# A change to a kernel

A Trainium2 kernel in raw Bass. Each change is traced through the code before it is run; then its result is given, and at the end why.

## The inputs

From the reference program:

~~~python
kernel_name = 'mk_flamingo_gated_d1_seqx_r4_59b707'
~~~

The reference program's inputs, by name, type and shape:

~~~text
x: float32 [4, 512, 256]
ctx_1024: float32 [4, 512, 256]
g_xattn: float32 [1]
g_ffn: float32 [1]
L0_xattn_wq: float32 [256, 256]
L0_xattn_bq: float32 [256]
L0_xattn_wk: float32 [256, 256]
L0_xattn_bk: float32 [256]
L0_xattn_wv: float32 [256, 256]
L0_xattn_bv: float32 [256]
L0_ffn_Wq: float32 [256, 256]
L0_ffn_Wk_c: float32 [256, 64]
L0_ffn_Wv_c: float32 [256, 64]
L0_ffn_Wk: float32 [64, 256]
L0_ffn_Wv: float32 [64, 256]
L0_ffn_Wo: float32 [256, 256]
L0_ffn_W_shared_in: float32 [256, 1024]
L0_ffn_W_shared_out: float32 [512, 256]
L0_ffn_W1_shared: float32 [256, 1024]
L0_ffn_W2_experts: float32 [8, 512, 256]
L0_ffn_Wg_gate: float32 [256, 2]
L0_ffn_We_gate: float32 [256, 8]
L0_ffn_group_bias: float32 [2]
L0_ffn_expert_bias: float32 [8]
L0_ffn_norm1_w: float32 [256]
L0_ffn_norm2_w: float32 [256]
~~~

## The kernel

This version passes the check below. Parts that the changes do not touch are left out, as marked.

~~~python
from contextlib import ExitStack
import numpy as np
import concourse.bass as bass
from concourse import mybir
F32 = mybir.dt.float32
BF16 = mybir.dt.bfloat16
I32 = mybir.dt.int32
U32 = mybir.dt.uint32
ALU = mybir.AluOpType
ACT = mybir.ActivationFunctionType
AX = mybir.AxisListType
P = 128
HG = 4
NTERM = 6
NPART = 3
# ... lines 16 to 25 left out
        eng.wait_ge(sem, value)
def flamingo_block(nc, x, ctx_in, g_xattn, g_ffn, wq, bq, wk, bk, wv, bv,
                   f_wq, f_wkc, f_wvc, f_wk, f_wv, f_wo, f_in, f_out, f_w1, f_w2,
                   f_gg, f_ge, f_gb, f_eb, n1, n2, rope, out):
    B, L, D = x.shape
    NH = 16
    DH = D // NH
    TT = L // P
    CT = D // P
    NG = NH // HG
    HID = f_out.shape[0]
    HT = HID // P
    NE = f_w2.shape[0]
    NGRP = f_gg.shape[1]
    EPG = NE // NGRP
    NR = NGRP + NE
    NT = B * TT
# ... lines 43 to 49 stand in the diff
    PAIRS = NH * TT // 2
    UNITS = NH * TT
    STEPS = UNITS // NG
    KTS = NG * TT
    SCR = [16 * 5, 16 * 3]
    SC = 1.0 / float(DH) ** 0.5
    VM = DH + 1
    assert (B, L, D, DH, CT, TT, DC, EPG) == (4, 512, 256, 16, 2, 4, 64, 4)
    INST = [("c", 0), ("c", 1), ("c", 2), ("c", 3), ("s", 0), ("s", 1), ("s", 2), ("s", 3)]
    NI = len(INST)
    GROUPS = NI * NG
    N_PAIRS = NI * PAIRS
    N_RING = N_PAIRS + GROUPS
    OWNER = {"c": "A" * 8 + "VV", "s": "AA" + "VV" + "A" + "VV" + "AA", "fa": "AA" + "VV"}
    HOOKS = {}
    for n in range(NI):
        m = n + 1
# ... lines 67 to 111 left out
    assert sorted(BORDERS) == sorted((c_, lane) for lane in range(2) for c_ in STARTS[lane][1:])
    COPIES = list(dict.fromkeys(c_ for c_, _ in BORDERS))
    ETILES = []
    def take_end(name, tiles, who):
        ETILES.extend((name, t, who) for t in tiles)
    NETT = 2 * HT
    LAST = [("turn", 0), ("nets", 0, 0, 2), ("fa",), ("turn", 1), ("nets", 0, 2, 4), ("fo",), ("router", 0), ("turn", 2),
            ("nets", 0, 4, 6), ("router", 1), ("nets", 0, 6, NETT), ("router", 2), ("turn", 3), ("nets", 1, 0, 2),
            ("router", 3), ("nets", 1, 2, NETT), ("nets", 2, 0, 4), ("totals",),
            ("nets", 2, 4, NETT), ("places",), ("nets", 3, 0, NETT), ("fout", 0), ("fout", 1), ("sorted", 0),
            ("fout", 2), ("routed", 0, 0, 6), ("sorted", 1), ("routed", 0, 6, NETT), ("fout", 3)]
    for b_ in range(1, B):
        if b_ + 1 < B:
            LAST += [("routed", b_, 0, 6), ("sorted", b_ + 1), ("routed", b_, 6, NETT)]
# ... lines 126 to 128 left out
    for name_, *at_ in LAST:
        if name_ in ("turn", "sorted"):
# ... lines 131 to 147 left out
    EAT = {(name, t): k for k, (name, t, _) in enumerate(ETILES)}
    def end_bank(name, t):
        return ps[:, END_BANKS[EAT[name, t] % 8], :]
    def end_emptied(name, t):
        k = EAT[name, t]
# ... lines 153 to 155 left out
    with es:
        def sb(name, shape, dt):
            return es.enter_context(nc.sbuf_tensor(name, shape, dt))
        def sem(name):
            return es.enter_context(nc.semaphore(name))
# ... lines 161 to 165 left out
        fin = sb("fin", [P, 2, CT, 2 * HID], F32)
        fout = sb("fout", [P, HT, D], F32)
        fg = sb("fg", [P, CT, NR], F32)
        bqk = sb("bqk", [P, 2, CT], F32)
        bv_bc = sb("bv_bc", [P, D], F32)
        n1_bc = sb("n1_bc", [P, D], F32)
        n2_bc = sb("n2_bc", [P, D], F32)
        gb_bc = sb("gb_bc", [P, NR], F32)
        gates = sb("gates", [P, 2], F32)
        tg = sb("tg", [P, 2], F32)
        rope_sb = sb("rope_sb", [P, 2, L], F32)
        identf = sb("identf", [P, P], F32)
        identb = sb("identb", [P, P], BF16)
        rank0 = sb("rank0", [P, 1, NGRP, EPG], F32)
        before_ = sb("before", [P, P], F32)
        ones = sb("ones", [P, P], F32)
        upto = sb("upto", [NT * NCLS // 2, 2, NT * NCLS + NCLS], F32)
# ... lines 183 to 191 stand in the diff
        sas = hS[:, 12:16].rearrange("p t c j -> p (t c j)").rearrange("p (a t n) -> p a t n", a=2, t=TT)
        sa = [sas[:, i] for i in range(2)]
        nT = sb("nT", [P, CT, L], F32)
        cT = sb("cT", [P, CT, L], F32)
        qk = [sb(f"qk{i}", [P, 2, L], F32) for i in range(2)]
        hT = sb("hT", [P, HT, L], F32)
        rb = [hT[:, 2 * X:2 * X + 2, :] for X in range(2)]
        mix = sb("mix", [P, NPART * 2 * L + 2 * TT * NH * VM], F32)
        pp = mix[:, 0:NPART * 2 * L].bitcast(BF16).rearrange("p (x r o l) -> p x r o l", x=2, r=NPART, o=2)
# ... lines 201 to 207 stand in the diff
        ks = stacks[0:KROWS, 1]
        oT = sb("oT", [P, L], F32)
        negm = sb("negm", [P, 2, TT, HG], F32)
        m2 = sb("m2", [P, 2, TT, MPART, HG], BF16)
        mTs = sb("mTs", [MPART * HG, 2, L], BF16)
        rec = sb("rec", [P, TT, HG], F32)
        NORMS = ["x", "x1", "y", "out"]
        NN = len(NORMS)
        bst = sb("bst", [P, NN, TT, 6], F32)
        mean = sb("mean", [P, TT], F32)
        mdif = sb("mdif", [P, TT], F32)
        nvar = sb("nvar", [P, TT], F32)
        scale_ = sb("scale", [P, 2 * NN, TT], F32)
        shift_ = sb("shift", [P, 2 * NN, TT], F32)
        mhalf = sb("mhalf", [P, TT], F32)
        th = [qk[k // 2][:, k % 2, :] for k in range(4)]
# ... lines 224 to 226 left out
        ostage = hT[:].rearrange("p k (u c) -> p (k u) c", u=2)
        hb = [t_.rearrange("p (c j) -> p c j", c=HT) for t_ in th]
# ... lines 229 to 242 left out
        oh = sb("oh", [P, NT * NCLS + NCLS], F32)
        tmp = sb("tmp", [P, 4 * NT * NCLS], F32)
        totb = sb("totb", [NT * NCLS // 2, 2, P], F32)
        placef = sb("placef", [P, NT], F32)
        place = sb("place", [P, NT], U32)
        bs = sb("bs", [P, NCLS], F32)
        btile = sb("btile", [P, NCLS], I32)
        leq = sb("leq", [P, NT, NCLS], F32)
        rbe = sb("rbe", [P, 4, NT], F32)
        ebase = sb("ebase", [P, 2, NT], I32)
        wb = sb("wb", [P, NT, 2], F32)
        wrest = sb("wrest", [P, NT, 2], F32)
        wsel = sb("wsel", [P, 2, 8], F32)
        tok = sb("tok", [P, NT], U32)
        ssq = sb("ssq", [P, NT], F32)
        rs = sb("rs", [P, NT], F32)
        ps = es.enter_context(nc.psum_tensor("ps", [P, 8, L], F32))
# ... lines 260 to 266 stand in the diff
        s_w2 = sem("expert_weights_loaded")
        s_ws = sem("small_weights_loaded")
        s_wn = sem("xattn_weights_loaded")
        s_id = sem("identity_steps")
        s_wt = sem("weight_transposed")
        s_wtd = sem("weight_copied")
        s_set = sem("setup_done")
        s_tg = sem("gate_tanh")
        s_ldx = [sem(f"x_loaded{i}") for i in range(B)]
        s_ldc = sem("ctx_loaded")
        s_src = sem("normed_ready")
        s_tf = sem("stage_tile_full")
        s_tv = sem("stage_tile_emptied_by_dve")
        s_ta = sem("stage_tile_emptied_by_act")
        s_p0 = [sem(f"first_part_ready{i}") for i in range(2)]
        s_r0 = [sem(f"first_rest_ready{i}") for i in range(2)]
        s_p1 = [sem(f"second_part_ready{i}") for i in range(2)]
# ... lines 284 to 296 left out
        s_mts = sem("turned_maximum_copied")
        s_mrow = sem("maximum_rows")
        s_sT = sem("score_full")
        s_exp = sem("exp_done")
        s_pv = sem("value_product")
        s_oc = sem("value_copied")
        s_sa = sem("self_attention_ready")
        s_xr = sem("block_normed")
        s_ef = sem("end_tile_full")
        s_ea = sem("end_tile_emptied_by_act")
        s_ev = sem("end_tile_emptied_by_dve")
        s_th = sem("tanh_ready")
        s_zr = sem("router_shifted")
        s_ez = sem("router_exp")
        s_cst = sem("sort_constants_ready")
        s_oh = sem("classes_ready")
        s_tot = sem("class_totals_ready")
# ... lines 314 to 320 stand in the diff
        s_ssh = sem("sorted_shared_loaded")
        s_hb = sem("border_tile_copied")
        s_ss = sem("squares_summed")
        s_rs = sem("result_scale_ready")
        s_fin = sem("result_ready")
        s_st = [sem(f"result_stored{i}") for i in range(8)]
        s_dve = sem("dve_chain")
        s_ini = sem("dve_setup_chain")
        s_one = sem("ones_ready")
        block = es.enter_context(nc.Block())
        turned, taken = [], LEAD
        for gi_ in range(GROUPS):
            for s_ in range(STEPS):
                taken += s_ % 2 and (gi_ * STEPS + s_) // 2 + LEAD < N_PAIRS
                if s_ == AT_HEADS and gi_ > 0:
                    taken += 1
                    turned.append(taken)
        assert taken + 1 == N_RING
        class Ring:
            n = 0
            def take(self):
                self.n += 1
                return self.n - 1, 2 + 2 * ((self.n - 1) % 2)
        GATES = [(name, b_, p_) for name in ("nets", "routed") for b_ in range(B) for p_ in range(HT)]
        def gate_done(k):
            name, b, p = GATES[k]
            return end_emptied(f"{name}{b}", 2 * p + 1)[1]
        def gate_half(k):
            name, b, p = GATES[k]
            return end_emptied(f"{name}{b}", 2 * p)[1]
        BORDER_USED = {c_: EAT["borders", j_ // 2] + 1 for j_, (c_, _) in enumerate(BORDERS)}
        N_CST = 13 + 3 * (len(STARTS[0]) + len(STARTS[1]))
        def group_inst(gi):
            return INST[gi // NG]
# ... lines 355 to 361 stand in the diff
            for s_, d_ in ((src[0], wq), (src[1], wk), (sa[0], wv)):
                sp.dma_start(s_[:, 0:CT, :], d_.rearrange("(o p) c -> p o c", p=P)).then_inc(s_wn, 16)
            load_ctx(0)
            load_x(1)
            small = (
                *((bqk[:, X, o:o + 1], b_.rearrange("(h o d) -> o d h", h=NH, o=2)[o]) for X, b_ in ((0, bq), (1, bk)) for o in range(2)),
                (bv_bc[:], bv.unsqueeze(0).to_broadcast([P, D])),
                (gates[:, 0:1], g_xattn.unsqueeze(0).to_broadcast([P, 1])),
                (gates[:, 1:2], g_ffn.unsqueeze(0).to_broadcast([P, 1])),
                (n2_bc[:], n2.unsqueeze(0).to_broadcast([P, D])),
                (hT[:, 0, :].rearrange("p (k n) -> p k n", k=CT), f_wq.rearrange("(k p) n -> p k n", p=P)),
                (hT[0:DC, 1, 0:D], f_wk),
            )
            assert len(small) == N_SMALL
            for d_, s_ in small:
                sp.dma_start(d_, s_, allow_slow_non_contiguous=True).then_inc(s_ws, 16)
            large = [
# ... lines 379 to 390 left out
            for d_, s_ in large:
                sp.dma_start(d_, s_).then_inc(s_w, 16)
            def next_ctx(b):
                m = INST.index(("c", b - 1))
                sp.wait_ge(s_ta, EMPTIED["proj", m, 3][1])
                load_ctx(b)
            next_ctx(1)
            def stack(n):
                par = n % 2
                for g in range(NG):
                    ge(sp, s_stk[g], (n - 1) * 64)
                def put(X, part, ready):
                    sp.wait_ge(ready[X], n + 1)
                    p_ = parts[X][:, part]
                    if X or Q_PART.count(part) == 1:
                        d_ = (scrk[par, part] if X else scrq[par, Q_PART.index(part)]).rearrange("(o p) t -> p o t", p=P)
                        sp.dma_start(d_, p_).then_inc(s_scr[X], 16)
# ... lines 408 to 410 left out
                    for o in range(2):
                        d_ = scrq[par, r:r + c, o * P:(o + 1) * P].rearrange("r p t -> p r t")
                        sp.dma_start(d_, p_[:, o, :].unsqueeze(1).to_broadcast([P, c, L])).then_inc(s_scr[0], 16)
# ... lines 414 to 416 left out
                for X in range(2):
                    sp.wait_ge(s_scr[X], (n + 1) * SCR[X])
                for g in range(NG):
                    ge(sp, s_sT, ((n - 1) * NG + g + 1) * STEPS)
# ... lines 421 to 423 left out
                    sp.dma_start(qs[0:STK, g], heads(scrq, NTERM)).then_inc(s_stk[g], 16)
                    row = 0
                    for terms in range(NPART, 0, -1):
                        sp.dma_start(ks[row:row + terms * DH, g], heads(scrk, terms)).then_inc(s_stk[g], 16)
# ... lines 428 to 434 left out
            stack(0)
            stack(1)
            next_ctx(2)
            load_x(2)
            load_x(3)
            for n in range(2, NI):
                stack(n)
                if n - 2 < N_LATE:
                    d_, s_ = late[n - 2]
                    sp.dma_start(d_, s_).then_inc(s_wl, 16)
                if INST[n] == ("c", 2):
                    next_ctx(3)
            sp.wait_ge(s_sT, NI * UNITS)
            for e in range(NE):
                sp.dma_start(w2[:, :, e, :], f_w2[e].rearrange("(k p) n -> p k n", p=P)).then_inc(s_w2, 16)
            def tiles_of(scr, b):
# ... lines 451 to 460 stand in the diff
                sp.dma_start(src[b], tiles_of(scrs, b)).then_inc(s_ssh, 16)
        @block.gpsimd
        def _(pool):
            k = [0]
            def link(ins):
                k[0] += 1
                ins.then_inc(s_pool, 1)
                pool.wait_ge(s_pool, k[0])
            pool.memset(identf[:], 0.0).then_inc(s_id, 1)
            pool.memset(identb[:], 0.0).then_inc(s_id, 1)
            pool.wait_ge(s_id, 2)
            for m in (identf, identb):
                pool.affine_select(out=m[:], in_=m[:], compare_op=ALU.not_equal, fill=1.0, base=0,
                                   pattern=[[-1, P]], channel_multiplier=1).then_inc(s_id, 1)
            link(pool.memset(mhalf[:], -0.5))
            def row_scale(b, kind):
                e = NORMS.index(kind)
                layer = kind in ("x", "x1")
                st = bst[:, e]
                sc = scale_[:, 2 * e + b % 2]
                pool.wait_ge(s_bst[kind], b + 1)
                pool.tensor_tensor(mdif[:], st[:, :, 1], st[:, :, 4], ALU.subtract)
                pool.tensor_tensor(mean[:], st[:, :, 1], st[:, :, 4], ALU.add)
                link(pool.tensor_tensor(nvar[:], st[:, :, 2], st[:, :, 5], ALU.add))
                pool.tensor_tensor(mdif[:], mdif[:], mdif[:], ALU.mult)
                pool.tensor_scalar(mean[:], mean[:], -0.5, None, ALU.mult)
                link(pool.tensor_scalar(nvar[:], nvar[:], 1.0 / D, 1e-5 if layer else 1e-6, ALU.mult, ALU.add))
                link(pool.tensor_scalar(mdif[:], mdif[:], 0.25, None, ALU.mult))
                link(pool.tensor_tensor(nvar[:], nvar[:], mdif[:], ALU.add))
                if not layer:
                    link(pool.tensor_tensor(mdif[:], mean[:], mean[:], ALU.mult))
                    link(pool.tensor_tensor(nvar[:], nvar[:], mdif[:], ALU.add))
                link(pool.tensor_tensor(sc, nvar[:], mhalf[:], ALU.pow))
                if layer:
                    link(pool.tensor_tensor(shift_[:, 2 * e + b % 2], mean[:], sc, ALU.mult))
                pool.sem_inc(s_ny[kind], 1)
# ... lines 497 to 505 left out
            def add_heads(b, g):
                xs = xin[b][:, :, g * HG * DH:(g + 1) * HG * DH]
# ... lines 508 to 510 left out
                link(pool.tensor_scalar(heads, heads, tg[:, 0:1], None, ALU.mult))
                link(pool.tensor_tensor(xs, xs, heads, ALU.add))
                if g == NG - 1:
                    pool.sem_inc(s_x1, 1)
            def stats(m):
                kind, b = INST[m]
                row_scale(b, "x" if kind == "c" else "x1")
            def constants():
                cells = NT * NCLS
                half = cells // 2
                pool.memset(before_[:], 1.0).then_inc(s_cst, 1)
                pool.memset(ones[:], 1.0).then_inc(s_cst, 1)
                pool.memset(upto[:], 1.0).then_inc(s_cst, 1)
                pool.wait_ge(s_cst, 3)
                pool.affine_select(out=before_[:], in_=before_[:], compare_op=ALU.is_gt, fill=0.0, base=0,
                                   pattern=[[1, P]], channel_multiplier=-1).then_inc(s_cst, 1)
                for i in range(2):
                    pool.affine_select(out=upto[:, i, 0:cells], in_=upto[:, i, 0:cells], compare_op=ALU.is_gt, fill=0.0,
                                       base=-half * i, pattern=[[1, cells]], channel_multiplier=-1).then_inc(s_cst, 1)
                    pool.affine_select(out=upto[:, i, cells:], in_=upto[:, i, cells:], compare_op=ALU.is_gt, fill=0.0,
                                       base=-half * i, pattern=[[NT, NCLS]], channel_multiplier=-1).then_inc(s_cst, 1)
                pool.iota(tstart[:], pattern=[[P, NT]], base=0, channel_multiplier=0,
                          allow_small_or_imprecise_dtypes=True).then_inc(s_cst, 1)
                pool.iota(runno[:], pattern=[[1, 8]], base=1, channel_multiplier=0,
# ... lines 535 to 541 stand in the diff
                    e = 0
                    for r, c in enumerate(STARTS[lane]):
                        end = STARTS[lane][r + 1] if r + 1 < len(STARTS[lane]) else NCLS
                        pool.memset(tabs[:, lane, c:c + 1], 1.0).then_inc(s_cst, 1)
                        pool.memset(tabs[:, 4 + lane, c:end], float(r + 1)).then_inc(s_cst, 1)
                        pool.memset(tabs[:, 2 + lane, c:c + 1], float(CLASSES[c][lane] - e)).then_inc(s_cst, 1)
                        e = CLASSES[c][lane]
            stats(0)
            stats(1)
            pool.memset(stacks[96:P, 1], 1.0).then_inc(s_one, 1)
            pool.wait_ge(s_one, 1)
            split(1)
            constants()
            for n in range(NI):
                for g in range(NG):
                    gi = n * NG + g
                    for s in range(STEPS):
                        if s == AT_HEADS and gi > 0 and group_inst(gi - 1)[0] == "c":
                            add_heads(group_inst(gi - 1)[1], (gi - 1) % NG)
                        for stage, m in HOOKS.get((n, g, s), []):
                            if stage == "stats":
                                stats(m)
                            elif stage == "proj":
                                split(m)
                            elif stage == "fa":
                                row_scale(m, "y")
            row_scale(B - 1, "y")
            def spread(dst, tile, source, done):
                pool.indirect_dma_start(dst[:], bass.IndirectOffsetOnAxis(ap=place[:, tile:tile + 1], axis=0), source, None).then_inc(done, 16)
            pool.wait_ge(s_plc, 1)
            for t in range(NT):
                spread(scrf, t, rows[:, t, :], s_scf)
            for b in range(B):
                for j in range(b * TT // 2, (b + 1) * TT // 2):
# ... lines 576 to 584 stand in the diff
                pool.tensor_tensor(rs[:, t:t + 1], rs[:, t:t + 1], mhalf[:, 0:1], ALU.pow).then_inc(s_rs, 1)
            outs = out.rearrange("b l c -> (b l) c")
            def store(t):
                pool.wait_ge(s_fin, t + 1)
                pool.indirect_dma_start(outs, bass.IndirectOffsetOnAxis(ap=tok[:, t:t + 1], axis=0),
                                        ostage[:, t % 8, :], None).then_inc(s_st[t % 8], 16)
            for t in range(NT):
                if t == NT - 1:
                    store(t - 1)
                result_scale(t)
                if 0 < t < NT - 1:
                    store(t - 1)
            store(NT - 1)
            for a in range(8):
                pool.wait_ge(s_st[a], 16 * NT // 8)
        @block.scalar
        def _(act):
# ... lines 602 to 618 left out
            def normalise(m, half):
                kind, b = INST[m]
                norm = "x" if kind == "c" else "x1"
                e = 2 * NORMS.index(norm) + b % 2
                act.wait_ge(s_ny[norm], b + 1)
                for tt in (2 * half, 2 * half + 1):
                    last = nc.scalar.activation(src[b][:, tt, :], xin[b][:, tt, :], ACT.Identity,
# ... lines 626 to 663 left out
            def project(m):
                kind = INST[m][0]
                for t in range(len(OWNER[kind])):
                    (cross_tile if kind == "c" else self_tile)(m, t)
# ... lines 668 to 709 left out
            def end_full(name, t):
                act.wait_ge(s_ef, EAT[name, t] + 1)
# ... lines 712 to 725 left out
            for name, *at in LAST:
                if name in ("turn", "sorted"):
                    end_turn(name, *at)
                elif name in ("nets", "routed"):
                    for p in range(HT):
                        if at[1] <= 2 * p < at[2]:
                            tanh((B * (name == "routed") + at[0]) * HT + p, name, at[0], p)
# ... lines 733 to 741 left out
            act.wait_ge(s_ev, gate_done(2 * B * HT - 1))
            for j, c in enumerate(COPIES):
                if j >= 4:
                    act.wait_ge(s_ef, BORDER_USED[COPIES[j - 4]])
# ... lines 746 to 748 left out
        def _(dve):
            k = [0]
            def mark(ins):
                k[0] += 1
                ins.then_inc(s_dve, 1)
            def settle():
                dve.wait_ge(s_dve, k[0])
            def link(ins):
                mark(ins)
                settle()
            def ready(s):
                settle()
# ... lines 761 to 768 left out
            def setup():
# ... lines 770 to 780 left out
                V.tensor_scalar(n2_bc[:], n2_bc[:], tg[:, 1:2], None, ALU.mult).then_inc(s_ini, 1)
# ... lines 782 to 787 left out
            def statistics(b, kind, t):
                ge(dve, s_ny[kind], b)
                for tt in range(TT):
                    mark(V.bn_stats(bst[:, NORMS.index(kind), tt, :], t[:, tt, :]))
                ready(s_bst[kind])
            def scaled(b, kind, dst, t, w):
                e = 2 * NORMS.index(kind) + b % 2
                dve.wait_ge(s_ny[kind], b + 1)
                for tt in range(TT):
                    mark(V.scalar_tensor_tensor(out=dst[:, tt, :], in0=t[:, tt, :], scalar=scale_[:, e, tt:tt + 1], in1=w[:],
                                                op0=ALU.mult, op1=ALU.mult))
                settle()
            def stats(m):
                kind, b = INST[m]
                if kind == "c":
                    dve.wait_ge(s_ldx[b], 16)
                else:
                    dve.wait_ge(s_x1, b + 1)
                statistics(b, "x" if kind == "c" else "x1", xin[b])
# ... lines 807 to 818 left out
            def cross_values(m):
                ge(dve, s_pv, (m - 1) * KTS)
                for h in range(TT // 2):
                    v = full(("proj", m, 8 + h)).rearrange("p (t h d) -> p t h d", t=2, h=NH)
                    for t in range(2):
                        ins = V.tensor_tensor(vp[m % 2][:, 2 * h + t, :, 0:DH], v[:, t],
                                              bv_bc[:].rearrange("p (h d) -> p h d", h=NH), ALU.add)
                        if t:
                            ins.then_inc(s_tv, 1)
                        else:
                            mark(ins)
                dve.wait_ge(s_tv, EMPTIED["proj", m, 9][1])
                ready(s_vp)
            def rotate(m, X):
# ... lines 833 to 835 left out
                mark(V.tensor_tensor(qk[X][:, 0, :], e, rope_sb[:, 0, :], ALU.mult))
                V.tensor_tensor(qk[X][:, 1, :], e, rope_sb[:, 1, :], ALU.mult).then_inc(s_tv, 1)
                o = full(("proj", m, t + 1))
                mark(V.scalar_tensor_tensor(out=rb[X][:, 0, :], in0=o, scalar=-1.0, in1=rope_sb[:, 1, :],
                                            op0=ALU.mult, op1=ALU.mult))
                V.tensor_tensor(rb[X][:, 1, :], o, rope_sb[:, 0, :], ALU.mult).then_inc(s_tv, 1)
                settle()
                dve.wait_ge(s_tv, EMPTIED["proj", m, t + 1][1])
                link(V.tensor_tensor(qk[X][:], qk[X][:], rb[X], ALU.add))
# ... lines 845 to 856 left out
            def add_tile(y, h, tile):
                yy = y[:, 2 * h:2 * h + 2, :]
                return V.tensor_tensor(yy, yy, tile.rearrange("p (t n) -> p t n", t=2), ALU.add)
            def self_output(b):
                for h in range(TT // 2):
                    add_tile(src[b], h, full(("fa", b, CT + h))).then_inc(s_tv, 1)
                dve.wait_ge(s_tv, EMPTIED["fa", b, 3][1])
                statistics(b, "y", src[b])
            def norm_y(b):
                scaled(b, "y", src[b], src[b], n1_bc)
                dve.sem_inc(s_xr, 1)
            ring = Ring()
            def row_max(q):
# ... lines 870 to 875 left out
                if p + 1 == PAIRS // NG:
# ... lines 877 to 879 left out
                    mark(V.tensor_tensor(o[:, :, 1, :], m, o[:, :, 0, :], ALU.subtract))
                    ready(s_m2)
            def heads_out(gi):
                kind, b = group_inst(gi)
                g = gi % NG
                c, bank = ring.take()
                if kind == "c" and g == 0:
# ... lines 887 to 890 left out
                V.tensor_tensor(sa[b % 2][:, :, g * HG * DH:(g + 1) * HG * DH].rearrange("p t (h d) -> p t h d", h=HG),
                                o[:, :, :, 0:DH], rec[:].unsqueeze(3).to_broadcast([P, TT, HG, DH]), ALU.mult).then_inc(s_re, 1)
                dve.wait_ge(s_re, c + 1)
                if kind == "c":
# ... lines 895 to 926 left out
            def end_full(name, t):
                dve.wait_ge(s_ef, EAT[name, t] + 1)
# ... lines 929 to 934 left out
            def route_logits(b):
                logits = end_full(f"router{b}", 0)[:, 0:TT * 16].rearrange("p (t n) -> p t n", t=TT)[:, :, 0:NR]
                V.tensor_tensor(lg[:, b * TT:(b + 1) * TT, :], logits, gb_bc[:].unsqueeze(1).to_broadcast([P, TT, NR]),
                                ALU.add).then_inc(s_ev, 1)
            def route_shift():
                end_settle(f"router{B - 1}", 0)
                mark(V.tensor_tensor(gmx[:], lg[:, :, 0:1], lg[:, :, 1:2], ALU.max))
                link(V.tensor_reduce(emx[:], el, AX.X, ALU.max))
                mark(V.tensor_tensor(zr[:, :, 0:NGRP], lg[:, :, 0:NGRP], gmx[:].to_broadcast([P, NT, NGRP]), ALU.subtract))
                mark(V.tensor_tensor(zr[:, :, NGRP:NR].rearrange("p t (g e) -> p t g e", g=NGRP), el,
                                     emx[:].unsqueeze(3).to_broadcast([P, NT, NGRP, EPG]), ALU.subtract))
                ready(s_zr)
            def route_group():
                dve.wait_ge(s_ez, 1)
                mark(V.tensor_reduce(esum[:], ee, AX.X, ALU.add))
                mark(V.tensor_tensor(gsum[:], ez[:, :, 0:1], ez[:, :, 1:2], ALU.add))
                mark(V.tensor_tensor(gtop[:], ez[:, :, 0:1], ez[:, :, 1:2], ALU.max))
                mark(V.tensor_tensor(gm[:, :, 1:2], ez[:, :, 1:2], ez[:, :, 0:1], ALU.is_gt))
                link(V.tensor_copy(rank[:], rank0[:].to_broadcast([P, NT, NGRP, EPG])))
                mark(V.reciprocal(esum[:], esum[:]))
                mark(V.reciprocal(gsum[:], gsum[:]))
                link(V.tensor_scalar(gm[:, :, 0:1], gm[:, :, 1:2], -1.0, 1.0, ALU.mult, ALU.add))
                mark(V.tensor_tensor(gtop[:], gtop[:], gsum[:], ALU.mult))
                link(V.tensor_tensor(gsel[:], gm[:], esum[:], ALU.mult))
                link(V.tensor_tensor(gsel[:], gsel[:], gtop[:].to_broadcast([P, NT, NGRP]), ALU.mult))
            def route_rank(d):
                link(V.tensor_tensor(cmp[:, :, :, 0:EPG - d], ee[:, :, :, d:EPG], ee[:, :, :, 0:EPG - d], ALU.is_gt))
                link(V.tensor_tensor(rank[:, :, :, 0:EPG - d], rank[:, :, :, 0:EPG - d], cmp[:, :, :, 0:EPG - d], ALU.add))
                link(V.tensor_tensor(rank[:, :, :, d:EPG], rank[:, :, :, d:EPG], cmp[:, :, :, 0:EPG - d], ALU.subtract))
            def route_weights():
                link(V.tensor_scalar(rank[:], rank[:], 1.5, None, ALU.is_lt))
                mark(V.tensor_tensor(cmp[:], rank[:], gm[:].unsqueeze(3).to_broadcast([P, NT, NGRP, EPG]), ALU.mult))
                link(V.tensor_tensor(we[:], rank[:], ee, ALU.mult))
                link(V.tensor_tensor(we[:], we[:], gsel[:].unsqueeze(3).to_broadcast([P, NT, NGRP, EPG]), ALU.mult))
            def classes():
                for j, (x0, x1) in enumerate(ORDER):
                    mark(V.tensor_tensor(ohc[:, j::NPAIR, :].rearrange("p g t -> p t g"), cmp[:, :, :, x0], cmp[:, :, :, x1], ALU.mult))
                ready(s_oh)
            def lanes():
                one, three, a, b = (wab[:, i] for i in range(4))
                mark(V.tensor_tensor(one, we[:, :, :, 1], rank[:, :, :, 0], ALU.mult))
                link(V.tensor_tensor(three, we[:, :, :, 3], rank[:, :, :, 2], ALU.mult))
                mark(V.tensor_tensor(a, we[:, :, :, 1], one, ALU.subtract))
                link(V.tensor_tensor(b, we[:, :, :, 3], three, ALU.subtract))
                mark(V.tensor_tensor(a, a, three, ALU.add))
                link(V.tensor_tensor(b, b, one, ALU.add))
                mark(V.tensor_tensor(a, a, we[:, :, :, 0], ALU.add))
                link(V.tensor_tensor(b, b, we[:, :, :, 2], ALU.add))
                mark(V.tensor_tensor(rows[:, :, D], a[:, :, 0], a[:, :, 1], ALU.add))
                mark(V.tensor_tensor(rows[:, :, D + 1], b[:, :, 0], b[:, :, 1], ALU.add))
            def run_numbers():
                dve.wait_ge(s_cst, N_CST)
                n = 2 * NCLS * NT
                t = tmp[:, 0:n].rearrange("p (x c t) -> p x c t", x=2, c=NCLS)
                link(V.tensor_tensor(t, ohc.unsqueeze(1).to_broadcast([P, 2, NCLS, NT]),
                                     tabs[:, 4:6, :].unsqueeze(3).to_broadcast([P, 2, NCLS, NT]), ALU.mult))
                link(V.tensor_reduce(rows[:, :, D + 2:D + 4].rearrange("p t x -> p x t"), t.rearrange("p x c t -> p x t c"), AX.X, ALU.add))
# ... lines 992 to 996 left out
            def places():
                o = end_full("places", 0)
                t = tmp[:, 0:NCLS * NT].rearrange("p (c t) -> p c t", c=NCLS)
                link(V.tensor_tensor(t, ohc, o[:, 0:NCLS * NT].rearrange("p (c t) -> p c t", c=NCLS), ALU.mult))
                link(V.tensor_reduce(placef[:], t.rearrange("p c t -> p t c"), AX.X, ALU.add))
                mark(V.tensor_copy(place[:], placef[:]))
                V.tensor_copy(bs[:], o[:, NCLS * NT:NCLS * NT + NCLS]).then_inc(s_ev, 1)
                ready(s_plc)
            def runs():
# ... lines 1006 to 1010 left out
                mark(V.tensor_tensor(t, leq[:].unsqueeze(1).to_broadcast([P, 4, NT, NCLS]),
                                     tabs[:, 0:4, :].unsqueeze(2).to_broadcast([P, 4, NT, NCLS]), ALU.mult))
                link(V.tensor_copy(btile[:], bs[:]))
                mark(V.tensor_reduce(rbe[:], t, AX.X, ALU.add))
                link(V.tensor_scalar(btile[:], btile[:], 7, None, ALU.logical_shift_right))
                mark(V.tensor_copy(ebase[:], rbe[:, 2:4, :]))
                ready(s_run)
            def sorted_weights():
                for b in range(B):
                    dve.wait_ge(s_srt[b], 16)
                wv, rn = srows[:, :, D:D + 2], srows[:, :, D + 2:D + 4]
                mark(V.tensor_copy(tok[:], srows[:, :, D + 4]))
                link(V.tensor_tensor(wb[:], rn, rbe[:, 0:2, :].rearrange("p x t -> p t x"), ALU.is_equal))
                link(V.tensor_tensor(wb[:], wb[:], wv, ALU.mult))
                link(V.tensor_tensor(wrest[:], wv, wb[:], ALU.subtract))
                for lane in range(2):
                    t = tmp[:, 0:8 * NT].rearrange("p (r t) -> p r t", r=8)
                    link(V.tensor_tensor(t, rn[:, :, lane].unsqueeze(1).to_broadcast([P, 8, NT]),
# ... lines 1029 to 1039 stand in the diff
                if k:
                    dve.wait_ge(s_ev, gate_done(k - 1))
                V.scalar_tensor_tensor(out=uu[:, k % 2, :], in0=th[k % 4], scalar=1.0, in1=end_full(f"{name}{b}", 2 * p),
                                       op0=ALU.add, op1=ALU.mult).then_inc(s_ev, 1)
                end_settle(f"{name}{b}", 2 * p)
                V.scalar_tensor_tensor(out=hS[:, b * TT:(b + 1) * TT, p, :], in0=uu[:, k % 2, :].rearrange("p (t j) -> p t j", t=TT),
                                       scalar=0.5, in1=end_full(f"{name}{b}", 2 * p + 1).rearrange("p (t j) -> p t j", t=TT),
                                       op0=ALU.mult, op1=ALU.mult).then_inc(s_ev, 1)
            def border(j):
                r = end_full("borders", j)
                for i in range(2):
                    c, lane = BORDERS[2 * j + i]
                    at = dve.value_load(btile[0:1, c:c + 1], min_val=0, max_val=NT - 1)
                    y = srows[:, bass.ds(at, 1), 0:D].rearrange("p o c -> p (o c)")
                    x = RUN[lane][c] - 1
                    ins = V.scalar_tensor_tensor(out=y, in0=r[:, i * D:(i + 1) * D], scalar=wsel[:, lane, x:x + 1], in1=y,
                                                 op0=ALU.mult, op1=ALU.add)
                    if i:
                        ins.then_inc(s_ev, 1)
                        end_settle("borders", j)
                    else:
                        link(ins)
            def base(t):
                r = end_full("base", t)
                y = srows[:, t, 0:D]
                link(V.scalar_tensor_tensor(out=y, in0=r[:, 0:D], scalar=wb[:, t, 0:1], in1=y, op0=ALU.mult, op1=ALU.add))
                V.scalar_tensor_tensor(out=y, in0=r[:, D:2 * D], scalar=wb[:, t, 1:2], in1=y, op0=ALU.mult, op1=ALU.add).then_inc(s_ev, 1)
                end_settle("base", t)
            def squares(t):
                y = srows[:, t, 0:D]
# ... lines 1070 to 1086 stand in the diff
            for h in range(TT // 2):
                add_tile(src[B - 1], h, end_full("fo", h)).then_inc(s_ev, 1)
            end_settle("fo", 1)
            statistics(B - 1, "y", src[B - 1])
            route_logits(0)
            gate(2)
            route_logits(1)
            norm_y(B - 1)
            gate(3)
            route_logits(2)
            gate(4)
            route_logits(B - 1)
            route_shift()
            gate(5)
            route_group()
            route_rank(1)
            gate(6)
            route_rank(2)
            route_rank(3)
            route_weights()
            gate(7)
            classes()
            lanes()
            gate(8)
            run_numbers()
            gate(9)
            totals()
            gate(10)
            gate(11)
            places()
            for k_ in range(12, 16):
                gate(k_)
            runs()
            for k_ in range(16, 2 * B * HT):
# ... lines 1121 to 1131 stand in the diff
            squares(0)
            for t in range(1, NT):
                if t == NT - 1:
                    finish(t - 1)
                base(t)
                squares(t)
                if t < NT - 1:
                    finish(t - 1)
            finish(NT - 1)
        @block.tensor
        def _(pe):
            MM, TR = nc.tensor.matmul, nc.tensor.transpose
            pe.wait_ge(s_id, 4)
            pe.wait_ge(s_wn, 48)
            for j, w in enumerate((src[0], src[1], sa[0])):
                for c in range(CT):
                    for o in range(CT):
# ... lines 1149 to 1174 left out
            def row_tile(o, h, w, r, rows):
                for t in range(2):
                    tt = 2 * h + t
                    last = product(o[:, t * D:(t + 1) * D], [(w[:, c, tt * P:(tt + 1) * P], r[:, c, :]) for c in range(rows)])
                return last
            def cross_tile(m, t):
                b = INST[m][1]
                o = take(("proj", m, t))
                if t < CT:
                    if t == 0:
                        pe.wait_ge(s_src, 2 * (m + 1))
                    last = turn(o, src[b], t)
# ... lines 1187 to 1200 left out
            def self_tile(m, t):
                b = INST[m][1]
                o = take(("proj", m, t))
                if t < CT:
# ... lines 1205 to 1207 left out
                    last = turn(o, src[b], t)
# ... lines 1209 to 1226 left out
            def project(m):
                kind = INST[m][0]
                for t in range(len(OWNER[kind])):
                    (cross_tile if kind == "c" else self_tile)(m, t)
# ... lines 1231 to 1320 left out
            def end_take(name, t):
                k = ends[0]
                ends[0] += 1
                assert EAT[name, t] == k
# ... lines 1325 to 1333 left out
            def end_turn(b):
                pe.wait_ge(s_xr, b + 1)
                for c in range(CT):
                    turn(end_take(f"turn{b}", c), src[b], c).then_inc(s_ef, 1)
            def sorted_turn(b):
                pe.wait_ge(s_srt[b], 16)
                for c in range(CT):
                    turn(end_take(f"sorted{b}", c), srows[:, b * TT:(b + 1) * TT, :], c).then_inc(s_ef, 1)
            def router(b):
                o = end_take(f"router{b}", 0)
                end_empty(EAT[f"turn{b}", CT - 1])
                for tt in range(TT):
                    last = product(o[:, tt * 16:tt * 16 + NR], [(xT[b][:, c, tt * P:(tt + 1) * P], fg[:, c, :]) for c in range(CT)])
                last.then_inc(s_ef, 1)
            def nets(b, tiles, name="nets"):
                for t in tiles:
# ... lines 1350 to 1352 left out
                    if t == 0:
                        end_empty(EAT[f"sorted{b}" if name == "routed" else f"turn{b}", CT - 1])
                    product(o, [(fin[:, int(name == "routed"), c, f:f + P], xT[b][:, c, :]) for c in range(CT)]).then_inc(s_ef, 1)
            HALF = NT * NCLS // 2
            def self_turn():
                pe.wait_ge(s_sa, B)
                for c in range(CT):
                    turn(end_take("fa", c), sa[(B - 1) % 2], c).then_inc(s_ef, 1)
            def self_output_end():
                for h in range(TT // 2):
                    o = end_take("fo", h)
                    if h == 0:
                        end_empty(EAT["fa", CT - 1])
                    row_tile(o, h, nT, fo, CT).then_inc(s_ef, 1)
            def totals():
                o = end_take("totals", 0)
                pe.wait_ge(s_oh, 1)
                pe.wait_ge(s_cst, N_CST)
                for i in range(2):
                    last = MM(o[0:HALF, i * P:(i + 1) * P], oh[:, i * HALF:(i + 1) * HALF], ones[:], start=True, stop=True)
                last.then_inc(s_ef, 1)
            def places():
                o = end_take("places", 0)
                pe.wait_ge(s_tot, 1)
                product(o[:, 0:NT * NCLS + NCLS], [(before_[:], oh[:])] + [(totb[:, i], upto[:, i]) for i in range(2)]).then_inc(s_ef, 1)
            def shared_output(b):
                for h in range(TT // 2):
                    o = end_take(f"fout{b}", h)
                    if h == 0:
                        end_empty(EAT[f"nets{b}", NETT - 1])
                    for t in range(2):
                        last = product(o[:, t * D:(t + 1) * D], [(hS[:, b * TT + 2 * h + t, c, :], fout[:, c, :]) for c in range(HT)])
                    last.then_inc(s_ef, 1)
            def borders():
                for j in range(len(BORDERS) // 2):
                    o = end_take("borders", j)
                    for i in range(2):
# ... lines 1390 to 1392 left out
                        last = product(o[:, i * D:(i + 1) * D], [(hb[at % 4][:, k, :], w2[:, k, CLASSES[c][lane], :]) for k in range(HT)])
                    last.then_inc(s_ef, 1)
            def base(t):
                if t == 0:
                    pe.wait_ge(s_w2, 16 * NE)
                    pe.wait_ge(s_run, 1)
                    end_empty(EAT[f"routed{B - 1}", NETT - 1])
                o = end_take("base", t)
                for lane in range(2):
                    e = pe.value_load(ebase[0:1, lane, t:t + 1], min_val=0, max_val=NE - 1)
                    last = product(o[:, lane * D:(lane + 1) * D],
                                   [(hS[:, t, k, :], w2[:, k, bass.ds(e, 1), :].rearrange("p o n -> p (o n)")) for k in range(HT)])
                last.then_inc(s_ef, 1)
            pe.wait_ge(s_wl, 16 * N_LATE)
            for name, *at in LAST:
# ... lines 1408 to 1423 left out
                elif name == "sorted":
# ... lines 1425 to 1442 left out
def kernel(**inputs):
# ... lines 1444 to 1448 left out
    B, L, D = given["x"].shape
    given["rope"] = rope_table(L, 16, 16)
    for name, a in given.items():
        arrays[f"in_{name}_dram"] = a
        args.append(nc.dram_tensor(f"in_{name}_dram", a.shape, mybir.dt.from_np(a.dtype), kind="ExternalInput").ap())
    args.append(nc.dram_tensor("out_dram", (B, L, D), F32, kind="ExternalOutput").ap())
# ... lines 1455 to 1457 left out
~~~

## The check

Each version is built for the chip and then run in the instruction-level simulator with its race detector on. The run must end, and the outputs must be finite and agree with the reference within bounds. A version can fail by a data race, a semaphore race, a deadlock, NaN or inf, wrong values, a read of memory that it has not written, or a refusal by the build. The simulator fills memory that was never written with NaN and refuses most reads of bytes that still belong to an earlier tile.

## Change 1, to the kernel above

~~~diff
--- before.py
+++ after.py
@@ -43,7 +43,8 @@
     NPAIR = EPG * (EPG - 1) // 2
     NCLS = NGRP * NPAIR
     NSTAGE = 4
-    ROW = D + 8
+    META = D + 8
+    ROW = META + D
     DC = f_wkc.shape[1]
     STK = NTERM * DH
     KROWS = STK + MPART
@@ -183,9 +184,9 @@
         tabs = sb("tabs", [P, 6, NCLS], F32)
         tstart = sb("tstart", [P, NT], F32)
         runno = sb("runno", [P, 8], F32)
-        xin = [sb(f"xin{i}", [P, TT, D], F32) for i in range(B)]
         rows = sb("rows", [P, NT, ROW], F32)
         src = [rows[:, i * TT:(i + 1) * TT, 0:D] for i in range(B)]
+        xin = [rows[:, i * TT:(i + 1) * TT, META:ROW] for i in range(B)]
         ctxs = sb("ctxs", [P, TT, D], F32)
         hS = sb("hS", [P, NT, HT, P], F32)
         prob = hS[:, 0:12].rearrange("p t c j -> p (t c j)").rearrange("p (s h l) -> p s h l", s=PROB_SLOTS, h=HG)
@@ -201,7 +202,7 @@
         parts = [pp[:, i] for i in range(2)]
         vv = mix[:, NPART * 2 * L:].rearrange("p (n t h d) -> p n t h d", n=2, t=TT, h=NH)
         vp = [vv[:, i] for i in range(2)]
-        srows = mix[:, 0:NT * ROW].rearrange("p (t c) -> p t c", t=NT)
+        srows = mix[:, 0:NT * META].rearrange("p (t c) -> p t c", t=NT)
         w2 = sb("w2", [P, HT, NE, D], F32)
         stacks = w2[:].rearrange("p k e d -> p (k e d)").bitcast(BF16).rearrange("p (x g h l) -> p x g h l", x=2, g=NG, h=HG)
         qs = stacks[0:KROWS, 0]
@@ -260,7 +261,6 @@
         scrq = nc.dram_tensor("scrq", [2, NTERM, DH * NH, L], BF16, kind="Internal").ap()
         scrk = nc.dram_tensor("scrk", [2, NPART, DH * NH, L], BF16, kind="Internal").ap()
         scrf = nc.dram_tensor("scrf", [NT * P, ROW], F32, kind="Internal").ap()
-        scrx = nc.dram_tensor("scrx", [NT * P, D], F32, kind="Internal").ap()
         scrs = nc.dram_tensor("scrs", [NT * P, D], F32, kind="Internal").ap()
         s_w = sem("weights_loaded")
         s_wl = sem("ffn_weights_loaded")
@@ -314,7 +314,7 @@
         s_plc = sem("places_ready")
         s_run = sem("runs_ready")
         s_scf = sem("rows_scattered")
-        s_scx = sem("x1_scattered")
+        s_y = sem("sorted_shared_added")
         s_scs = [sem(f"shared_scattered{i}") for i in range(NSTAGE)]
         s_srt = [sem(f"sorted_rows_loaded{i}") for i in range(B)]
         s_sx1 = sem("sorted_x1_loaded")
@@ -355,7 +355,7 @@
         @block.sync
         def _(sp):
             def load_x(b):
-                sp.dma_start(xin[b][:], x[b:b + 1].rearrange("b (t p) c -> p (b t) c", p=P)).then_inc(s_ldx[b], 16)
+                sp.dma_start(xin[b], x[b:b + 1].rearrange("b (t p) c -> p (b t) c", p=P)).then_inc(s_ldx[b], 16)
             def load_ctx(b):
                 sp.dma_start(ctxs[:], ctx_in[b:b + 1].rearrange("b (t p) c -> p (b t) c", p=P)).then_inc(s_ldc, 16)
             load_x(0)
@@ -451,10 +451,9 @@
                 return scr[b * TT * P:(b + 1) * TT * P].rearrange("(t p) c -> p t c", p=P)
             sp.wait_ge(s_scf, 16 * NT)
             for b in range(B):
-                sp.dma_start(srows[:, b * TT:(b + 1) * TT, :], tiles_of(scrf, b)).then_inc(s_srt[b], 16)
-            sp.wait_ge(s_scx, 16 * NT)
+                sp.dma_start(srows[:, b * TT:(b + 1) * TT, :], tiles_of(scrf, b)[:, :, 0:META]).then_inc(s_srt[b], 16)
             for b in range(B):
-                sp.dma_start(xin[b][:], tiles_of(scrx, b)).then_inc(s_sx1, 16)
+                sp.dma_start(xin[b], tiles_of(scrf, b)[:, :, META:ROW]).then_inc(s_sx1, 16)
             for i in range(NSTAGE):
                 sp.wait_ge(s_scs[i], 16 * NT // NSTAGE)
             for b in range(B):
@@ -535,7 +534,7 @@
                           allow_small_or_imprecise_dtypes=True).then_inc(s_cst, 1)
                 pool.iota(rows[:, :, D + 4], pattern=[[P, NT]], base=0, channel_multiplier=1,
                           allow_small_or_imprecise_dtypes=True).then_inc(s_cst, 1)
-                pool.memset(rows[:, :, D + 5:ROW], 0.0).then_inc(s_cst, 1)
+                pool.memset(rows[:, :, D + 5:META], 0.0).then_inc(s_cst, 1)
                 pool.memset(tabs[:, 0:4, :], 0.0).then_inc(s_cst, 1)
                 pool.wait_ge(s_cst, 13)
                 for lane in range(2):
@@ -576,9 +575,11 @@
                     pool.wait_ge(s_ea, end_emptied(f"fout{b}", j % (TT // 2))[1])
                     for t in range(2):
                         spread(scrs, 2 * j + t, held[:, j % NSTAGE, t * D:(t + 1) * D], s_scs[j % NSTAGE])
-                if b == 1:
-                    for t in range(NT):
-                        spread(scrx, t, xin[t // TT][:, t % TT, :], s_scx)
+            pool.wait_ge(s_ssh, 16 * B)
+            for b in range(B):
+                pool.wait_ge(s_srt[b], 16)
+                y = srows[:, b * TT:(b + 1) * TT, 0:D]
+                pool.tensor_tensor(y, y, src[b], ALU.add).then_inc(s_y, 1)
             def result_scale(t):
                 pool.wait_ge(s_ss, t + 1)
                 link(pool.tensor_scalar(rs[:, t:t + 1], ssq[:, t:t + 1], 1.0 / D, 1e-6, ALU.mult, ALU.add))
@@ -1029,11 +1030,6 @@
                                          runno[:].unsqueeze(2).to_broadcast([P, 8, NT]), ALU.is_equal))
                     link(V.tensor_tensor(t, t, wrest[:, :, lane].unsqueeze(1).to_broadcast([P, 8, NT]), ALU.mult))
                     link(V.tensor_reduce(wsel[:, lane, :], t, AX.X, ALU.add))
-            def add_shared(b):
-                if b == 0:
-                    dve.wait_ge(s_ssh, 16 * B)
-                y = srows[:, b * TT:(b + 1) * TT, 0:D]
-                mark(V.tensor_tensor(y, y, src[b], ALU.add))
             def gate(k):
                 name, b, p = GATES[k]
                 dve.wait_ge(s_th, k + 1)
@@ -1070,17 +1066,19 @@
                 mark(V.tensor_tensor_reduce(out=tmp[:, 0:D], in0=y, in1=y, scale=1.0, scalar=0.0, op0=ALU.mult, op1=ALU.add,
                                             accum_out=ssq[:, t:t + 1]))
                 ready(s_ss)
-            def finish(t):
                 if t >= 8:
                     dve.wait_ge(s_st[t % 8], 16 * (t // 8))
                 elif t == 0:
                     for i in range(NSTAGE):
                         dve.wait_ge(s_scs[i], 16 * NT // NSTAGE)
                     dve.wait_ge(s_sx1, 16 * B)
+                mark(V.tensor_tensor(ostage[:, t % 8, :], y, n2_bc[:], ALU.mult))
+            def finish(t):
                 o = ostage[:, t % 8, :]
                 dve.wait_ge(s_rs, t + 1)
-                link(V.scalar_tensor_tensor(out=o, in0=srows[:, t, 0:D], scalar=rs[:, t:t + 1], in1=n2_bc[:], op0=ALU.mult, op1=ALU.mult))
-                mark(V.tensor_tensor(o, o, xin[t // TT][:, t % TT, :], ALU.add))
+                settle()
+                mark(V.scalar_tensor_tensor(out=o, in0=o, scalar=rs[:, t:t + 1], in1=xin[t // TT][:, t % TT, :],
+                                            op0=ALU.mult, op1=ALU.add))
                 ready(s_fin)
             gate(0)
             gate(1)
@@ -1121,11 +1119,9 @@
                 gate(k_)
                 if k_ == 24:
                     sorted_weights()
-                if k_ == 2 * B * HT - 2:
-                    for b in range(B):
-                        add_shared(b)
             settle()
             dve.wait_ge(s_run, 1)
+            dve.wait_ge(s_y, B)
             base(0)
             for j in range(len(BORDERS) // 2):
                 border(j)
~~~

### Trace

1. Hunks in order.
 - Constants: META = D+8 = 264, ROW = META+D = 520.
 - SBUF: the four `xin` tensors go, and `xin[i]` becomes `rows[:, i*TT:(i+1)*TT, 264:520]`.
 - `srows` keeps a 264-float pitch over `mix`.
 - DRAM: `scrx` goes and `scrf` widens to 520 columns.
 - Semaphores: `s_scx` goes and `s_y` arrives.
 - `load_x` drops a `[:]`.
 - Sync loads: `srows` from `scrf` columns 0:264, `xin` from columns 264:520, and the `s_scx` wait goes.
 - Pool memset is bounded by META.
 - Pool: the x1 spreads go. Pool now waits on `s_ssh` and each `s_srt[b]`, adds `src[b]` into `srows[..., 0:D]`, and increments `s_y`.
 - DVE: `add_shared` goes, along with its call at `k_ == 2*B*HT-2`.
 - DVE: `squares` takes the store waits and writes `ostage`; `finish` becomes one fused op.
 - DVE: `dve.wait_ge(s_y, B)` comes before `base(0)`.

2. Space and shapes. `rows` grows by 16 x 256 x 4 = 16384 bytes per partition. The four removed `xin` tensors held 4 x 4 x 256 x 4 = 16384 bytes, so the sum is unchanged. `srows` needs 16 x 264 = 4224 floats. `mix` holds 3 x 2 x 512 + 2 x 4 x 16 x 17 = 5248, as before. In `rows`, columns 0:256 are `src`, 256:264 are metadata and 264:520 are `xin`, all disjoint. Uses such as `xin[b][:, tt, :]` index a view the same way.

3. Is x1 final when `spread(scrf, t, rows[:, t, :], s_scf)` reads all 520 columns? Pool writes x1 itself in `add_heads`, with `link(pool.tensor_tensor(xs, xs, heads, ALU.add))`, which waits for completion. The spreads come later on Pool, after `s_plc`. The `src` part was already spread that way. This closes on the `link` and on `pool.wait_ge(s_plc, 1)`.

4. Does reloading `xin[b]` overwrite bytes still being scattered? Sync passes `sp.wait_ge(s_scf, 16 * NT)` = 256 before any of these loads, and the new x1 source is `scrf` itself, covered by that same wait. The Trainium skill on DMA says that only the full completion count means the data has landed. Here every one of the 16 spreads adds 16 and all 256 are awaited, so removing `s_scx` loses nothing.

5. New tail on DVE. `squares(0)` waits for every `s_scs` and for `s_sx1`, then writes `ostage[:, 0]`. `finish(0)` waits for `s_rs` ≥ 1, settles the product and adds `xin`. Middle trip: `squares(8)` waits for `s_st[0]` ≥ 16, which comes from `store(0)`. Pool issues that store after `result_scale(1)`, which needs only `s_ss` ≥ 2, and `s_fin` 1 comes from `finish(0)`. Last trip: `finish(14)` runs before `squares(15)`. `squares(15)` needs `store(7)`, issued after `result_scale(8)`. `store(14)` precedes `result_scale(15)` and needs `s_fin` 15, which `finish(14)` has given. There is no cycle. Algebraically, y·n2·rs + x1 is the same result. The operands are SBUF fp32 with `[P,1]` scalars, which is legal.

6. The Pool add, on the DVE side. `base(0)` reads `srows` after `dve.wait_ge(s_y, B)`, and four in-place adds give 4. `sorted_weights` reads columns 256:261 only, which the add does not touch. `src[b]` is filled before `s_ssh` reaches 64. These pairs are ordered.

7. The Pool add, on the TensorE side. `sorted_turn(b)` is `pe.wait_ge(s_srt[b], 16)` and then `turn(..., srows[:, b*TT:(b+1)*TT, :], c)` for both c. It reads columns 0:256, the unmixed normed rows. Does anything make Pool wait until those reads are over?

8. The old order: DVE called `add_shared` after `gate(30)`. `gate` takes its PSUM operands through `end_full`, whose `dve.wait_ge(s_ef, ...)` waits for routed tiles that TensorE issues after `("sorted", 3)`. That wait covered all sorted transposes. It went out with the removed block.

9. The new order: Pool waits for `s_ssh` ≥ 64 and `s_srt[b]` ≥ 16. `s_srt[b]` comes from the load of `srows`, so it orders only the write. `s_ssh` comes from Sync loads behind `s_scs`, those come from Pool spreads, and those wait on `pool.wait_ge(s_ea, end_emptied(f"fout{b}", ...)[1])`. The latest event in that chain is the emptying of `fout3`.

10. Where `fout3` stands in `LAST`: `("sorted", 1), ("routed", 0, 6, NETT), ("fout", 3)`. The loop then appends `("routed", 1, 0, 6), ("sorted", 2), ("routed", 1, 6, NETT)`, and for b_ = 2 `("routed", 2, 0, 6), ("sorted", 3), ...`. So sorted 0 and 1 precede fout 3 on TensorE and are covered by its in-order completion. Sorted 2 and 3 come after it.

11. Could the `s_ea` count include the emptying of the sorted tiles? The count awaited is the one belonging to `fout3`, and the sorted 2 and 3 tiles stand later in the end-tile list. Pool's other printed waits before the adds (`s_plc`, `s_ea`) reach no later TensorE work. Hence for b = 2 and 3 Pool writes `srows[:, 8:16, 0:256]` while TensorE's transposes of the same bytes may still be pending. The skill's overview describes engines as independent processors synchronised only by semaphores. This suspicion stays open: there is no edge in that direction.

12. The reverse direction: TensorE's sorted turn does not wait on `s_y` either, so the pair is unordered both ways. The 16 shared scatters and four loads may delay Pool past TensorE in practice, which could leave the values right. That is timing only.

13. Remaining places. `s_y` has a single writer and a full-count wait, so it has no semaphore race. The memset to META keeps the metadata columns written, and `N_CST` keeps its count since no `s_cst` increment was added or dropped.

14. Forecast: space, shapes, scatter contents and the store rotation hold. The certain fault is Pool's in-place add into `srows` for batches 2 and 3, unordered with TensorE's `sorted_turn(2)` and `sorted_turn(3)`, because the gate waits that stood before `add_shared` are gone. The race detector should report it first; wrong values would appear only if Pool actually overtook TensorE.

Verdict before the run: it fails with a data race (chance of passing: 6 in 100).

### Result

The version failed with a data race.

~~~text
RaceCondition: Single-core race (core 0)
WRITE(mix) without proper synchronization with prior op READ(mix) which is PE instruction #2318, but this WRITE is only synchronized with PE instructions through #2305.
Prior Instruction I-8890 :  PE Matmult wait:S[end_tile_emptied_by_act]>=21 out=[dt.float32@ps_set+1024:[[4096, 128], [1, 128]]] in=[dt.float32@identf_set:[[128, 128], [1, 128]], dt.float32@mix_set+2112:[[5248, 128], [1, 128]]] start_tensor_calc=True stop_tensor_calc=True is_transpose=True tile_size=(128, 128) tile_position=(0, 0) 
Current Instruction I-998 :  PL TensorTensor wait:S[sorted_rows_loaded2]>=16 out=[dt.float32@mix_set+2112:[[5248, 128], [264, 4], [1, 256]]] in=[dt.float32@mix_set+2112:[[5248, 128], [264, 4], [1, 256]], dt.float32@rows_set+4160:[[8320, 128], [520, 4], [1, 256]]] op=AluOpType.add  update:S[sorted_shared_added]++1
~~~

## Trying a fix

Steps 7 to 11 found this fault. The write I-998 starts at mix+2112 = 8 x 264, batch 2, after `sorted_rows_loaded2`; the unordered read is PE #2318, a `sorted_turn(2)` transpose. The write is ordered only through #2305. Each add needs the `s_ef` count of its own last sorted tile.

~~~diff
--- before.py
+++ after.py
@@ -579,4 +579,5 @@
             for b in range(B):
                 pool.wait_ge(s_srt[b], 16)
+                pool.wait_ge(s_ef, EAT[f"sorted{b}", CT - 1] + 1)
                 y = srows[:, b * TT:(b + 1) * TT, 0:D]
                 pool.tensor_tensor(y, y, src[b], ALU.add).then_inc(s_y, 1)
~~~

`s_ef` rises once per end tile, in TensorE order, so the new count covers both transposed column blocks of batch b, and a later increment follows the counted ones. TensorE reaches `sorted3` without needing `s_y` or a result store, so no cycle appears. No allocation or other count changes. The remaining risk is a second race hidden by this one, in the earlier `xin` reload or the new result tail. Chance of passing: 87 in 100.

The patched version passed the check.

The run confirms that the race is gone and that no second fault appears in the simulator; the patched version was not run on a chip. The patch cures the fault. "Each add needs" is too wide: batches 0 and 1 were already ordered through `fout3`. Only the unsafe overlap of an add with its own transposes is given up. One wait for `sorted{B-1}` before the loop would also serve, but would hold batch 2 until batch 3's turn.

## Why change 1 failed

The deciding rule is the one in the Trainium skill's overview: engines run independently, and unsynchronised access to the same memory is a real hazard. A load's semaphore orders the load, not a later reader of its bytes. In the passing kernel the add ran on DVE after `gate(30)`, whose `end_full` waits on TensorE tiles issued after the last sorted transposes.

A chip could therefore be harmed: routed expert inputs for batches 2 and 3 could include the shared output. Not run.

The trace in hindsight. The forecast was right. Steps 9 to 11 decided it, and the message names batch 2, the first they left open.

One cause is misworded. Step 8's "It went out with the removed block" and step 14's "the gate waits that stood before `add_shared` are gone" are false: `gate` and its `end_full` waits still stand on DVE. The add left DVE's queue, so Pool never passes them.

The patched version, built on the same change, supports the space, scatter and store-rotation steps under the simulator.

To carry over. When an in-place write moves from one engine to another, list every reader of the bytes that the old engine's queue order or earlier waits put before the write, and check that the new engine's write is ordered after each reader has finished, directly or through a chain of waits, and not only after the load that filled them.
